# A change to a kernel

A Trainium2 kernel in raw Bass. Each change is traced through the code before it is run; then its result is given, and at the end why.

## The inputs

From the reference program:

~~~python
kernel_name = 'mk_conv_preact_d1_conv_nchw192_834165'
_drawn_inputs = setup_inputs
def setup_inputs(seed: int = 0):
    np.random.seed(seed)
    _w = jnp.asarray
    def _rec_inputs():
        import jax
        import jax.numpy as jnp
        _gk = jax.random.key(seed)
        x = -0.000357 + 1 * jax.random.normal(jax.random.fold_in(_gk, 1), (32, 192, 56, 56), jnp.float32)
        return x
    x = _rec_inputs()
    def _L0_conv_setup():
        import jax, jax.numpy as jnp
        import numpy as np
        B, CIN, H, W = (32, 192, 56, 56)
        COUT, K, PAD, STRIDE = (192, 3, 1, 1)
        key = jax.random.key(seed)
        k1, k2 = jax.random.split(key, 2)
        x = jax.random.normal(k1, (B, CIN, H, W), dtype=jnp.float32)
        weight = jax.random.normal(k2, (COUT, CIN * K * K), dtype=jnp.float32) * 0.02
        bias = jnp.zeros((COUT,), dtype=jnp.float32)
        return {'x': x, 'weight': weight, 'bias': bias}
    _L0_conv_all = _L0_conv_setup()
    _L0_conv_in = {k: v for k, v in _L0_conv_all.items() if k in ('weight', 'bias', )}
    del _L0_conv_all
    return {
        "x": x,
        "L0_conv_weight": _L0_conv_in["weight"],
        "L0_conv_bias": _L0_conv_in["bias"],
    }
def setup_inputs(seed=0):
    import zlib
    import numpy as np
    out = dict(_drawn_inputs(seed))
    spreads = {'L0_conv_bias': (0.0, 0.1)}
    factors = {}
    for name, (base, spread) in spreads.items():
        noise = np.random.default_rng([zlib.crc32(name.encode()), seed]).standard_normal(out[name].shape)
        drawn = base * np.exp(spread * noise) if base else spread * noise
        out[name] = jnp.asarray(drawn.astype(out[name].dtype))
    for name, factor in factors.items():
        out[name] = (out[name] * factor).astype(out[name].dtype)
    return out
~~~

## The kernel

This version passes the check below. Parts that the changes do not touch are left out, as marked.

~~~python
from contextlib import ExitStack
import numpy as np
import concourse.bass as bass
from concourse import mybir
F32 = mybir.dt.float32
F16 = mybir.dt.float16
BF16 = mybir.dt.bfloat16
I32 = mybir.dt.int32
ALU = mybir.AluOpType
ACT = mybir.ActivationFunctionType
AX = mybir.AxisListType
P = 128
IMAGES, CH, H, W = 32, 192, 56, 56
REST = CH - P
GROUPS, EPS = 32, 1e-5
# ... lines 16 to 18 left out
PAIRS = IMAGES // 2
OUT = 4
POINTS = OUT + 2
TILES = (4, 3, 4, 3)
STEPS = len(TILES)
FIRST_ROW = [OUT * sum(TILES[:j]) for j in range(STEPS)]
MAXT = max(TILES)
WP = W + 2
assert OUT * sum(TILES) == H
SLOT = {1: 0, 3: 1, 2: 2, 4: 3, 0: 4, 5: 5}
STAGES, CHAINS = POINTS // 2, 2
A, B, R = 0, 1, 2
V_SCALE = 32.0
# ... lines 32 to 34 left out
FORWARD = {R: 0, A: 1, B: 2}
# ... lines 36 to 41 left out
def preact_conv(nc, x, w_rows, w_cols, bias, matrices, identity, out):
    with ExitStack() as ctx:
        def sb(name, shape, dt=F32):
            return ctx.enter_context(nc.sbuf_tensor(name, shape, dt))
        def sem(name):
            return ctx.enter_context(nc.semaphore(name))
        xt = sb("xt", [P, 2, 3, H + 2, W])
        diff = sb("diff", [P, MAXT, OUT, W])
        quad = sb("quad", [P, MAXT, 2, W])
        v = sb("v", [P, MAXT, POINTS, W])
        va = sb("va", [P, 2, 2, 2, MAXT, POINTS, WP], F16)
        vr = sb("vr", [P, 2, MAXT, POINTS, WP], F16)
# ... lines 54 to 60 stand in the diff
        us = sb("us", [P, POINTS, CH], F16)
        mats = sb("mats", [P, 4, P])
        ident = sb("ident", [P, P])
        ones = sb("ones", [P, P])
        zeros = sb("zeros", [P, W])
        biases = sb("biases", [P, 2])
        unscale = sb("unscale", [P, 2])
        scales = sb("scales", [P, 4, 2])
        diag = sb("diag", [P, 2, P])
        row_scale = sb("row_scale", [P, CH])
        unread = sb("unread", [P, H * W], BF16)
# ... lines 72 to 94 stand in the diff
        WIDE = TAPS * CH
        wr = [flat[:, i * WIDE:(i + 1) * WIDE] for i in (0, 1)]
        wc = [flat[:, i * WIDE:(i + 1) * WIDE].rearrange("p (i k o) -> p i k o", i=3, k=KX)
              for i in (2, 3)]
        PLANE = KX * CH
        u = [flat[:, at:at + 4 * PLANE].rearrange("p (s n) -> p s n", s=4) for at in (0, 4 * WIDE)]
        low_rest = st[:, 1].rearrange("p i a t s c -> p (i a t s c)")[:, 0:POINTS * PLANE]\
            .rearrange("p (s k o) -> p s k o", s=POINTS, k=KX)
        ps = ctx.enter_context(nc.psum_tensor("ps", [P, 8, 512], F32))
        STAT = 3 * CHAINS
        x_loaded = [[sem(f"x_loaded{p}{t}") for t in range(3)] for p in range(2)]
        rows_loaded = sem("rows_loaded")
        cols_loaded = [sem("cols_loaded0"), sem("cols_loaded1")]
        ident_loaded = sem("ident_loaded")
        const_loaded = sem("const_loaded")
        cleared = sem("cleared")
        set_dve = sem("set_dve")
        diag_ready = sem("diag_ready")
        spread_out = sem("spread_out")
        weights_summed = sem("weights_summed")
        planes_ready = sem("planes_ready")
# ... lines 116 to 134 stand in the diff
        low_ready = [sem(f"low_ready{t}") for t in range(3)]
        stacked = [[sem(f"stacked{p}{i}") for i in (0, 1)] for p in (0, 1)]
        products = sem("products")
        copied = [sem(f"copied{t}") for t in range(3)]
        halved = sem("halved")
        rowed = [sem(f"rowed{t}") for t in range(3)]
        finished = [sem(f"finished{t}") for t in range(3)]
        y_stored = [[sem(f"y_stored{p}{t}") for t in range(3)] for p in range(2)]
# ... lines 143 to 149 stand in the diff
            g0, g2 = (wc[c][:, i].rearrange("p k o -> p (k o)") for i in (0, 2))
            for slots, planes, f in ((slice(0, 4, 2), u[c][:, 0:4:2], -1.0 / 6),
                                     (slice(1, 4, 2), u[c][:, 1:4:2], 1.0 / 24),
                                     (SLOT[0], g0, 0.25), (SLOT[5], g2, 0.125)):
                to = "p s k o -> p s (k o)" if isinstance(slots, slice) else "p k o -> p (k o)"
                yield high_[:, slots].rearrange(to), low_[:, slots].rearrange(to), planes, f
        block = ctx.enter_context(nc.Block())
        @block.sync
        def _(sp):
            def load(first, par, t):
                if t != R:
                    sp.dma_start(xt[:, par, t, 1:H + 1],
                                 x[bass.ds(first + t, 1), 0:P].rearrange("n c h w -> (n c) h w"))\
                      .then_inc(x_loaded[par][t], 16)
                else:
                    for i in (0, 1):
                        sp.dma_start(xt[i * REST:(i + 1) * REST, par, R, 1:H + 1],
                                     x[bass.ds(first + i, 1), P:CH].rearrange("n c h w -> (n c) h w"))\
                          .then_inc(x_loaded[par][R], 16)
            def store(first, par, t, j):
                rows = slice(FIRST_ROW[j], FIRST_ROW[j] + OUT * TILES[j])
                held = slice(rows.start + 1, rows.stop + 1)
                if t != R:
                    sp.dma_start(out[bass.ds(first + t, 1), 0:P, rows].rearrange("n c h w -> (n c) h w"),
                                 xt[:, par, t, held]).then_inc(y_stored[par][t], 16)
                else:
                    for i in (0, 1):
                        sp.dma_start(out[bass.ds(first + i, 1), P:CH, rows].rearrange("n c h w -> (n c) h w"),
                                     xt[i * REST:(i + 1) * REST, par, t, held]).then_inc(y_stored[par][t], 16)
            def stack(j, sp_):
                n = TILES[j] * POINTS * WP
                for i in (0, 1):
                    mine = slice(i * REST, (i + 1) * REST)
                    high = vr[mine, 0].rearrange("p t s c -> p (t s c)")
                    low = vr[mine, 1].rearrange("p t s c -> p (t s c)")
                    s1 = st[:, sp_, i, 0].rearrange("p t s c -> p (t s c)")
                    s2 = st[:, sp_, i, 1].rearrange("p t s c -> p (t s c)")
                    sp.dma_start(s1[0:REST, 0:n], high[:, 0:n]).then_inc(stacked[sp_][i], 16)
                    sp.dma_start(s1[REST:P, 0:n], low[:, 0:n]).then_inc(stacked[sp_][i], 16)
                    sp.dma_start(s2[0:REST, 0:n], high[:, 0:n]).then_inc(stacked[sp_][i], 16)
                    sp.dma_start(s2[REST:P, 0:n - 1], high[:, 1:n]).then_inc(stacked[sp_][i], 16)
            sp.dma_start(wr[0], w_rows[0:P]).then_inc(rows_loaded, 16)
            for i in (0, 1):
                sp.dma_start(wr[1][i * REST:(i + 1) * REST], w_rows[P:CH]).then_inc(rows_loaded, 16)
            sp.dma_start(ident[:], identity).then_inc(ident_loaded, 16)
            sp.dma_start(wc[0], w_cols[0:P]).then_inc(cols_loaded[0], 16)
            for t in (A, B, R):
                load(0, 0, t)
            for i in (0, 1):
                sp.dma_start(wc[1][i * REST:(i + 1) * REST], w_cols[P:CH]).then_inc(cols_loaded[1], 16)
            sp.dma_start(mats[:], matrices).then_inc(const_loaded, 16)
            sp.dma_start(biases[:, 0:1], bias[0:P]).then_inc(const_loaded, 16)
            for i in (0, 1):
                sp.dma_start(biases[i * REST:(i + 1) * REST, 1:2], bias[P:CH]).then_inc(const_loaded, 16)
            for par in (0, 1):
                for t in (A, B, R):
                    sp.sem_inc(y_stored[par][t], CREDIT)
            sp.wait_ge(low_ready[R], 1)
            stack(0, 0)
            sp.wait_ge(weights_ready, 1)
            def body(m, first=False, last=False):
                for par in (0, 1):
                    final = last and par == 1
                    image = 4 * m + 2 * par
                    for j in range(STEPS):
# ... lines 215 to 235 stand in the diff
                sp.wait_ge(finished[t], STEPS * PAIRS)
                store(IMAGES - 2, 1, t, STEPS - 1)
            for par in (0, 1):
                for t in (A, B, R):
                    sp.wait_ge(y_stored[par][t], STEPS * UNIT_INC[t] * (PAIRS // 2) + CREDIT)
        @block.tensor
        def _(pe):
            def average(rnd):
                src = (split_mean, split_spread)[rnd]
                for at, mats_ in ((slice(0, 2), (AA, RA)), (slice(2, 4), (AR, RR))):
# ... lines 246 to 248 left out
                mm.then_inc(moments_out, 1)
            def stage_of_products(stage, t, j):
# ... lines 251 to 253 left out
                for chain in range(CHAINS):
# ... lines 255 to 266 left out
                    for i_term, (lhs, tile_of, which, kx) in enumerate(terms):
                        for i in images:
                            at = slice(0, P) if t != R else slice(i * REST, (i + 1) * REST)
                            mm = nc.tensor.matmul(ps[at, CHAINS * t + chain, 0:n * W], lhs, tile_of(i, which, kx),
                                                  start=(stage == 0 and i_term == 0),
                                                  stop=(i_term == len(terms) - 1), skip_group_check=stage > 0)
                mm.then_inc(products, 1)
            pe.wait_ge(cleared, 1)
            pe.wait_ge(diag_ready, 1)
            nc.tensor.matmul(ps[:, 0, 0:P], ones[:], diag[:, 0], start=True, stop=True)
# ... lines 277 to 283 stand in the diff
            pe.wait_ge(weights_ready, 1)
            def body(n, last=False):
                for j in range(STEPS):
                    k = STEPS * n + j
                    for stage in range(STAGES):
                        for t in (A, B, R):
# ... lines 290 to 299 stand in the diff
                            stage_of_products(stage, t, j)
            for n in range(PAIRS):
                body(n, last=n == PAIRS - 1)
        @block.scalar
        def _(act):
            def sum_x(p, par, t, m, at):
                act.wait_ge(x_loaded[par][t], UNIT_INC[t] * (m + 1))
                act.wait_ge(summed, SUMS * p + at)
                nc.scalar.activation(unread[:], x_flat(par, t), ACT.Copy, accum_out=total[:, t:t + 1])\
# ... lines 309 to 323 stand in the diff
                to = va[:, j % 2, t, 0, 0:n] if t != R else vr[:, 0, 0:n]
                nc.scalar.mul(to[:, :, :, 1:1 + W].rearrange("p t s c -> p (t s) c"),
                              v[:, 0:n].rearrange("p t s c -> p (t s) c"), rstd[:, par, t:t + 1])\
                  .then_inc(high_ready, 1)
            def copy_stage(stage, k, t, j):
                n, c = TILES[j] * W, t // 2
                act.wait_ge(products, STEP_PRODUCTS * k + 3 * stage + t + 1)
                if stage == 0:
                    act.wait_ge(halved, 3 * k + t + 1)
                else:
# ... lines 334 to 356 stand in the diff
            act.wait_ge(weights_ready, 1)
            def body(m, first=False, last=False):
                for par in (0, 1):
                    final = last and par == 1
                    p, p_par = 2 * m + par + 1, 1 - par
                    for j in range(STEPS):
# ... lines 363 to 456 stand in the diff
            def link(ins):
# ... lines 458 to 472 stand in the diff
                nc.vector.tensor_tensor(diff[:, 0:n].rearrange("p t i c -> p (t i c)"),
                                        g[:, 2:OUT * n + 2].rearrange("p h c -> p (h c)"),
                                        g[:, 0:OUT * n].rearrange("p h c -> p (h c)"), ALU.subtract)
                d12 = g[:, 1:1 + OUT * n].rearrange("p (t i) c -> p t (i c)", i=OUT)[:, :, 0:2 * W]
                d34 = g[:, 1:1 + OUT * n].rearrange("p (t i) c -> p t (i c)", i=OUT)[:, :, 2 * W:4 * W]
                nc.vector.scalar_tensor_tensor(quad[:, 0:n].rearrange("p t i c -> p t (i c)"), d12, -4.0, d34,
                                               ALU.mult, ALU.add).then_inc(diffed, 1)
            def transform(k, t, par, j):
                n = TILES[j]
                dve.wait_ge(diffed, 3 * k + FORWARD[t] + 1)
                d01 = diff[:, 0:n, 0:2].rearrange("p t i c -> p t (i c)")
                d23 = diff[:, 0:n, 2:4].rearrange("p t i c -> p t (i c)")
                nc.vector.scalar_tensor_tensor(v[:, 0:n, 4:6].rearrange("p t i c -> p t (i c)"), d01, -4.0, d23,
                                               ALU.mult, ALU.add)
                for i, sign in ((3, ALU.add), (4, ALU.subtract)):
                    nc.vector.scalar_tensor_tensor(v[:, 0:n, SLOT[i]], diff[:, 0:n, 1], 2.0, diff[:, 0:n, 2],
                                                   ALU.mult, sign)
                nc.vector.scalar_tensor_tensor(v[:, 0:n, SLOT[1]], quad[:, 0:n, 1], mean6[:, par, t:t + 1],
                                               quad[:, 0:n, 0], ALU.add, ALU.add)
                nc.vector.tensor_tensor(v[:, 0:n, SLOT[2]], quad[:, 0:n, 1], quad[:, 0:n, 0], ALU.subtract)\
                  .then_inc(v_ready, 1)
            def low(k, t, par, j):
                n = TILES[j]
                dve.wait_ge(high_ready, 3 * k + FORWARD[t] + 1)
                src = va[:, j % 2, t] if t != R else vr
                view = lambda part_: src[:, part_, 0:n, :, 1:1 + W].rearrange("p t s c -> p (t s) c")
                nc.vector.scalar_tensor_tensor(view(1), v[:, 0:n].rearrange("p t s c -> p (t s) c"),
                                               rstd[:, par, t:t + 1], view(0), ALU.mult, ALU.subtract)\
                  .then_inc(low_ready[t], 1)
            def halve(k, t, j):
                n = TILES[j] * W
                dve.wait_ge(copied[t], STAGES * k + 3)
                nc.vector.scalar_tensor_tensor(rest[:, t, :, 0:n], prod[:, t, 0, :, 0:n], 2.0, prod[:, t, 1, :, 0:n],
                                               ALU.mult, ALU.subtract).then_inc(halved, 1)
            def rows(k, t, j):
# ... lines 508 to 529 stand in the diff
            nc.vector.memset(zeros[:], 0.0).then_inc(cleared, 1)
# ... lines 531 to 540 stand in the diff
            dve.sem_inc(halved, 3)
            dve.wait_ge(weights_summed, 2)
            link(nc.vector.tensor_scalar(scales[:, 1], scales[:, 0], LEAST, None, ALU.max))
            link(nc.vector.tensor_scalar(scales[:, 2].bitcast(I32), scales[:, 1].bitcast(I32), EXPONENT, None,
                                         ALU.bitwise_and))
            link(nc.vector.tensor_scalar(unscale[:], scales[:, 2], 1.0 / (U_SCALE * V_SCALE), None, ALU.mult))
            link(nc.vector.reciprocal(scales[:, 3], unscale[:]))
            dve.wait_ge(ident_loaded, 16)
            for c in (0, 1):
                link(nc.vector.tensor_scalar(diag[:, c], ident[:], scales[:, 3, c:c + 1], 1.0 / V_SCALE,
                                             ALU.mult, ALU.mult))
            dve.sem_inc(diag_ready, 1)
            dve.wait_ge(spread_out, 1)
            link(nc.vector.tensor_copy(row_scale[:, 0:P], ps[:, 0, 0:P]))
            link(nc.vector.tensor_copy(row_scale[:, P:CH], ps[:, 1, 0:REST]))
            def scale_weights(c):
                dve.wait_ge(cols_loaded[c], 16 * (c + 1))
                g = wc[c].rearrange("p i k o -> p (i k) o")
                link(nc.vector.tensor_tensor(g, g, row_scale[:].unsqueeze(1).to_broadcast([P, TAPS, CH]), ALU.mult))
            def transform_weights(c):
                g0, g1, g2 = (wc[c][:, i].rearrange("p k o -> p (k o)") for i in range(3))
                to = {i: u[c][:, SLOT[i]] for i in range(1, 5)}
                nc.vector.tensor_tensor(to[1], g0, g2, ALU.add)
# ... lines 564 to 571 stand in the diff
                for n, (high_, low_, planes, f) in enumerate(u_parts(c)):
                    if c == 1:
# ... lines 574 to 581 stand in the diff
            for high_, _, planes, f in u_parts(0):
                ins = nc.vector.tensor_scalar(high_, planes, f, None, ALU.mult)
            link(ins)
            weights_low_parts(0)
            scale_weights(1)
            transform_weights(1)
            dve.sem_inc(planes_ready, 1)
            weights_low_parts(1)
            for i in (0, 1):
                mine = slice(i * REST, (i + 1) * REST)
                nc.vector.tensor_copy(us[mine], low_rest[mine, :, i])
            link(nc.vector.tensor_copy(ul[:], low_rest[:, :, KX - 1]))
            dve.sem_inc(weights_ready, 1)
            dve.wait_ge(const_loaded, 64)
            dve.wait_ge(mean_ready, 1)
            for t in (R, A, B):
                if t != R:
                    dve.wait_ge(low_ready[(R, A)[t]], 1)
# ... lines 600 to 605 stand in the diff
                    p = 2 * m + par + 1
# ... lines 607 to 653 stand in the diff
                rows(STEPS * PAIRS - 1, t, STEPS - 1)
                add_x(STEPS * PAIRS - 1, t, 1, STEPS - 1)
def kernel(x, L0_conv_weight, L0_conv_bias):
    import concourse.bacc as bacc
# ... lines 658 to 673 left out
~~~

## The check

Each version is built for the chip and then run in the instruction-level simulator with its race detector on. The run must end, and the outputs must be finite and agree with the reference within bounds. A version can fail by a data race, a semaphore race, a deadlock, NaN or inf, wrong values, a read of memory that it has not written, or a refusal by the build. The simulator fills memory that was never written with NaN and refuses most reads of bytes that still belong to an earlier tile.

## Change 1, to the kernel above

~~~diff
--- before.py
+++ after.py
@@ -54,7 +54,7 @@
         st = sb("st", [P, 2, 2, 2, MAXT, POINTS, WP], F16)
         prod = sb("prod", [P, 3, STAGES, CHAINS, MAXT * W])
         rest = sb("rest", [P, 3, CHAINS, MAXT * W])
-        part = sb("part", [P, MAXT, OUT, W])
+        part = sb("part", [P, 2, MAXT, OUT, W])
         ua = sb("ua", [P, 2, POINTS, KX, CH], F16)
         ur = sb("ur", [P, POINTS, KX, CH], F16)
         ul = sb("ul", [P, POINTS, CH], F16)
@@ -72,23 +72,16 @@
         total = sb("total", [P, 3])
         neg_mean = sb("neg_mean", [P, 3])
         squares = sb("squares", [P, 3])
-        spread = sb("spread", [P, 3])
         dev = sb("dev", [P, 3])
-        neg_group = sb("neg_group", [P, 3])
-        group_mask = sb("group_mask", [P, 4])
         split_mean = sb("split_mean", [P, 4])
         split_spread = sb("split_spread", [P, 4])
-        mean4 = sb("mean4", [P, 4])
-        picked = sb("picked", [P, 4])
-        rstd4 = sb("rstd4", [P, 4])
-        ve = sb("ve", [P, 4])
-        sd = sb("sd", [P, 4])
-        r0 = sb("r0", [P, 4])
-        r1 = sb("r1", [P, 4])
-        half = sb("half", [P, 4])
-        three = sb("three", [P, 4])
-        zero = sb("zero", [P, 2])
-        per_channel = sb("per_channel", [P, 3])
+        mean = sb("mean", [P, 3])
+        mean_side = sb("mean_side", [P, 3])
+        ve = sb("ve", [P, 3])
+        sd = sb("sd", [P, 3])
+        eps = sb("eps", [P, 1])
+        r0 = sb("r0", [P, 3])
+        r1 = sb("r1", [P, 3])
         rstd = sb("rstd", [P, 2, 3])
         mean6 = sb("mean6", [P, 2, 3])
         flat = xt[:, 1, :, :, :].rearrange("p u h w -> p (u h w)")
@@ -116,19 +109,13 @@
         weights_high = sem("weights_high")
         weights_ready = sem("weights_ready")
         summed = sem("summed")
-        means_split = sem("means_split")
         moments_out = sem("moments_out")
-        means_ready = sem("means_ready")
+        centred = sem("centred")
+        mean_ready = sem("mean_ready")
         spread_ready = sem("spread_ready")
-        var_ready = sem("var_ready")
         sd_ready = sem("sd_ready")
-        inverse_ready = sem("inverse_ready")
-        stat_pool = sem("stat_pool")
-        pool_set = sem("pool_set")
+        stat_dve = sem("stat_dve")
         rstd_ready = sem("rstd_ready")
-        sp_passed = sem("sp_passed")
-        pool_passed = sem("pool_passed")
-        mean_ready = sem("mean_ready")
         diffed = sem("diffed")
         v_ready = sem("v_ready")
         high_ready = sem("high_ready")
@@ -143,7 +130,7 @@
         STACK_INC = 4 * 16
         UNIT_INC = [16, 16, 32]
         STEP_PRODUCTS = 3 * STAGES
-        SUMS = 9
+        SUMS, CENTRED = 10, 7
         CREDIT = 16
         def u_parts(c):
             high_, low_ = (ua[:, 0], ua[:, 1]) if c == 0 else (ur[:], low_rest)
@@ -215,21 +202,20 @@
                         k = 8 * m + 4 * par + j
                         if not (final and j == STEPS - 1):
                             sp.wait_ge(low_ready[R], k + 2)
-                            sp.sem_inc(sp_passed, 1)
                             if not (first and (par, j) == (0, 0)):
                                 sp.wait_ge(products, STEP_PRODUCTS * k)
-                            sp.sem_inc(sp_passed, 1)
                             stack((j + 1) % STEPS, (j + 1) % 2)
-                        if not (first and (par, j) == (0, 0)):
-                            for t in (A, B, R):
-                                sp.wait_ge(finished[t], k)
-                                sp.sem_inc(sp_passed, 1)
-                                store(image - (2 if j == 0 else 0), par if j else 1 - par, t, (j - 1) % STEPS)
-                        if j == 0 and not final:
-                            for t in (A, B, R):
-                                sp.wait_ge(y_stored[1 - par][t], STEPS * UNIT_INC[t] * (m + par) + CREDIT)
-                                sp.sem_inc(sp_passed, 1)
-                                load(image + 2, 1 - par, t)
+                        def finish(*units):
+                            if not (first and (par, j) == (0, 0)):
+                                for t in units:
+                                    sp.wait_ge(finished[t], k)
+                                    store(image - (2 if j == 0 else 0), par if j else 1 - par, t, (j - 1) % STEPS)
+                            if j == 0 and not final:
+                                for t in units:
+                                    sp.wait_ge(y_stored[1 - par][t], STEPS * UNIT_INC[t] * (m + par) + CREDIT)
+                                    load(image + 2, 1 - par, t)
+                        finish(A, B)
+                        finish(R)
             for m in range(PAIRS // 2):
                 body(m, first=m == 0, last=m == PAIRS // 2 - 1)
             for t in (A, B, R):
@@ -277,7 +263,7 @@
             nc.tensor.matmul(ps[:, 1, 0:REST], ones[0:REST], diag[0:REST, 1, 0:REST], start=True, stop=True)\
               .then_inc(spread_out, 1)
             pe.wait_ge(const_loaded, 64)
-            pe.wait_ge(means_split, 1)
+            pe.wait_ge(summed, 7)
             average(0)
             pe.wait_ge(spread_ready, 1)
             average(1)
@@ -290,10 +276,10 @@
                             if stage == 0 and t != R:
                                 pe.wait_ge(low_ready[t], k + 1)
                                 pe.wait_ge(stacked[j % 2][t], STACK_INC * (2 * n + j // 2 + 1))
-                            if (j, stage, t) == (2, 0, A) and not last:
-                                pe.wait_ge(means_split, n + 2)
+                            if (j, stage, t) == (1, 2, B) and not last:
+                                pe.wait_ge(summed, SUMS * (n + 1) + 7)
                                 average(0)
-                            if (j, stage, t) == (2, 1, B) and not last:
+                            if (j, stage, t) == (2, 1, R) and not last:
                                 pe.wait_ge(spread_ready, n + 2)
                                 average(1)
                             pe.wait_ge(copied[t], STAGES * k + stage + 1)
@@ -309,15 +295,52 @@
                   .then_inc(summed, 1)
                 act.wait_ge(summed, SUMS * p + at + 1)
                 nc.scalar.mul(neg_mean[:, t:t + 1], total[:, t:t + 1], -1.0 / (H * W)).then_inc(summed, 1)
+            def split_means(p):
+                nc.scalar.mul(split_mean[:, 0:2], total[:, 0:2], -1.0 / (H * W))
+                for i in (0, 1):
+                    mine = slice(i * REST, (i + 1) * REST)
+                    ins = nc.scalar.mul(split_mean[mine, 2 + i:3 + i], total[mine, 2:3], -1.0 / (H * W))
+                ins.then_inc(summed, 1)
             def sum_squares(p, par, t, at):
                 act.wait_ge(summed, SUMS * p + at)
                 nc.scalar.activation(unread[:], x_flat(par, t), ACT.Square, bias=neg_mean[:, t:t + 1],
                                      accum_out=squares[:, t:t + 1]).then_inc(summed, 1)
+            def centre(p, par):
+                act.wait_ge(moments_out, 2 * p + 1)
+                nc.scalar.mul(mean[:, 0:2], ps[:, STAT, 0:2], -1.0).then_inc(centred, 1)
+                for i in (0, 1):
+                    mine = slice(i * REST, (i + 1) * REST)
+                    nc.scalar.mul(mean[mine, 2:3], ps[mine, STAT, 2 + i:3 + i], -1.0).then_inc(centred, 1)
+                act.wait_ge(centred, CENTRED * p + 3)
+                nc.scalar.mul(mean_side[:], mean[:], float(W)).then_inc(centred, 1)
+                nc.scalar.mul(mean6[:, par], mean[:], 6.0)
+                for t in (R, A, B):
+                    ins = nc.scalar.activation(xt[:, par, t, 0:H + 2:H + 1],
+                                               zeros[:].unsqueeze(1).to_broadcast([P, 2, W]),
+                                               ACT.Identity, bias=mean[:, t:t + 1])
+                ins.then_inc(mean_ready, 1)
+                act.wait_ge(centred, CENTRED * p + 4)
+                for t in (A, B, R):
+                    nc.scalar.activation(dev[:, t:t + 1], neg_mean[:, t:t + 1], ACT.Square,
+                                         bias=mean_side[:, t:t + 1], scale=float(W)).then_inc(centred, 1)
             def x_flat(par, t):
                 return xt[:, par, t, 1:H + 1].rearrange("p h w -> p (h w)")
+            def split_spreads(p):
+                act.wait_ge(summed, SUMS * p + 10)
+                act.wait_ge(centred, CENTRED * (p + 1))
+                for t, mine, at in ((A, slice(0, P), 0), (B, slice(0, P), 1),
+                                    (R, slice(0, REST), 2), (R, slice(REST, P), 3)):
+                    ins = nc.scalar.activation(split_spread[mine, at:at + 1], squares[mine, t:t + 1], ACT.Identity,
+                                               bias=dev[mine, t:t + 1])
+                ins.then_inc(spread_ready, 1)
             def deviation(p):
-                act.wait_ge(var_ready, p + 1)
-                nc.scalar.activation(sd[:], ve[:], ACT.Sqrt).then_inc(sd_ready, 1)
+                act.wait_ge(moments_out, 2 * p + 2)
+                for at, mine, col in ((slice(0, 2), slice(0, P), slice(0, 2)),
+                                      (slice(2, 3), slice(0, REST), slice(2, 3)),
+                                      (slice(2, 3), slice(REST, P), slice(3, 4))):
+                    ins = nc.scalar.activation(sd[mine, at], ps[mine, STAT + 1, col], ACT.Sqrt,
+                                               bias=eps[mine], scale=1.0 / (H * W))
+                ins.then_inc(sd_ready, 1)
             def high(k, t, par, j):
                 n = TILES[j]
                 act.wait_ge(v_ready, 3 * k + FORWARD[t] + 1)
@@ -334,23 +357,23 @@
                     act.wait_ge(rowed[t], k + 1)
                 nc.scalar.mul(prod[:, t, stage, :, 0:n], ps[:, CHAINS * t:CHAINS * (t + 1), 0:n], unscale[:, c:c + 1])\
                   .then_inc(copied[t], 1)
-            act.wait_ge(cleared, 1)
+            act.wait_ge(cleared, 7)
             nc.scalar.activation(sd[:, 0:1], ones[:, 0:1], ACT.Sqrt)
             act.wait_ge(rows_loaded, 48)
             for c in (0, 1):
                 nc.scalar.activation(wr[c], wr[c], ACT.Abs, accum_out=scales[:, 0, c:c + 1]).then_inc(weights_summed, 1)
             sum_x(0, 0, A, 0, 0)
             sum_x(0, 0, B, 0, 2)
-            sum_squares(0, 0, A, 4)
-            sum_x(0, 0, R, 0, 5)
-            sum_squares(0, 0, B, 7)
-            sum_squares(0, 0, R, 8)
+            sum_x(0, 0, R, 0, 4)
+            split_means(0)
+            for t in (A, B, R):
+                sum_squares(0, 0, t, 7 + t)
+            centre(0, 0)
+            split_spreads(0)
             act.wait_ge(planes_ready, 1)
             for high_, _, planes, f in u_parts(1):
                 nc.scalar.mul(high_, planes, f).then_inc(weights_high, 1)
             deviation(0)
-            act.wait_ge(cleared, 4)
-            act.wait_ge(const_loaded, 64)
             act.wait_ge(rstd_ready, 1)
             for t in (R, A, B):
                 high(0, t, 0, 0)
@@ -363,94 +386,46 @@
                         k = 8 * m + 4 * par + j
                         ahead = not (final and j == STEPS - 1)
                         jn, par_n = (j + 1) % STEPS, (par + (j + 1) // STEPS) % 2
-                        copy_stage(0, k, A, j)
+                        stats = j if not final else None
+                        if stats == 2:
+                            centre(p, p_par)
                         if ahead:
                             if jn == 0:
                                 act.wait_ge(rstd_ready, p + 1)
                             for i in (0, 1):
                                 act.wait_ge(stacked[j % 2][i], STACK_INC * (4 * m + 2 * par + j // 2 + 1))
                             high(k + 1, R, par_n, jn)
-                        if j == 1 and not final:
+                        copy_stage(0, k, A, j)
+                        if stats == 1:
                             sum_x(p, p_par, B, m + par, 2)
-                        if j == 2 and not final:
-                            sum_squares(p, p_par, R, 8)
+                        if stats == 2:
+                            sum_squares(p, p_par, B, 8)
                         copy_stage(0, k, B, j)
                         copy_stage(0, k, R, j)
-                        if j == 1 and not final:
-                            sum_squares(p, p_par, A, 4)
                         if ahead:
                             high(k + 1, A, par_n, jn)
+                        if stats == 2:
+                            sum_squares(p, p_par, R, 9)
+                            split_spreads(p)
                         copy_stage(1, k, A, j)
+                        if stats == 1:
+                            sum_x(p, p_par, R, m + par, 4)
+                            split_means(p)
                         copy_stage(1, k, B, j)
-                        if j == 1 and not final:
-                            sum_x(p, p_par, R, m + par, 5)
+                        if stats == 2:
+                            deviation(p)
                         copy_stage(1, k, R, j)
-                        if j == 2 and not final:
-                            deviation(p)
                         if ahead:
                             high(k + 1, B, par_n, jn)
                         copy_stage(2, k, A, j)
-                        if j == 1 and not final:
-                            sum_squares(p, p_par, B, 7)
+                        if stats == 1:
+                            sum_squares(p, p_par, A, 7)
                         copy_stage(2, k, B, j)
-                        if j == 0 and not final:
+                        if stats == 0:
                             sum_x(p, p_par, A, m + par, 0)
                         copy_stage(2, k, R, j)
             for m in range(PAIRS // 2):
                 body(m, first=m == 0, last=m == PAIRS // 2 - 1)
-        @block.gpsimd
-        def _(pool):
-            CHAIN = 13
-            def link(ins, p, i):
-                ins.then_inc(stat_pool, 1)
-                pool.wait_ge(stat_pool, CHAIN * p + i)
-            def split(to, src):
-                nc.gpsimd.tensor_tensor(to[:, 0:3], src[:], group_mask[:, 0:3], ALU.mult)
-                return nc.gpsimd.tensor_tensor(to[:, 3:4], src[:, 2:3], group_mask[:, 3:4], ALU.mult)
-            def pick(to, src, p, i):
-                link(nc.gpsimd.tensor_tensor(picked[:], src[:], group_mask[:], ALU.mult), p, i)
-                nc.gpsimd.tensor_tensor(to[:, 0:2], picked[:, 0:2], zero[:], ALU.add)
-                link(nc.gpsimd.tensor_tensor(to[:, 2:3], picked[:, 2:3], picked[:, 3:4], ALU.add), p, i + 1)
-            def split_means(p):
-                pool.wait_ge(summed, SUMS * p + 7)
-                split(split_mean, neg_mean).then_inc(means_split, 1)
-            def group_spread(p, par):
-                pool.wait_ge(means_ready, p + 1)
-                pick(neg_group, mean4, p, 1)
-                pool.sem_inc(pool_passed, 1)
-                for t in (R, A, B):
-                    nc.gpsimd.tensor_scalar(xt[:, par, t, 0:H + 2:H + 1],
-                                            zeros[:].unsqueeze(1).to_broadcast([P, 2, W]),
-                                            neg_group[:, t:t + 1], None, ALU.subtract)
-                nc.gpsimd.tensor_scalar(mean6[:, par], neg_group[:], -6.0, None, ALU.mult).then_inc(mean_ready, 1)
-                link(nc.gpsimd.tensor_tensor(dev[:], neg_mean[:], neg_group[:], ALU.subtract), p, 3)
-                link(nc.gpsimd.tensor_tensor(dev[:], dev[:], dev[:], ALU.mult), p, 4)
-                pool.wait_ge(summed, SUMS * (p + 1))
-                link(nc.gpsimd.tensor_tensor(spread[:], squares[:], per_channel[:], ALU.mult), p, 5)
-                link(nc.gpsimd.tensor_tensor(spread[:], spread[:], dev[:], ALU.add), p, 6)
-                split(split_spread, spread).then_inc(spread_ready, 1)
-            def group_rstd(p, par):
-                pool.wait_ge(inverse_ready, p + 1)
-                nc.gpsimd.tensor_tensor(r1[:], ve[:], r0[:], ALU.mult)
-                link(nc.gpsimd.tensor_scalar(half[:], r0[:], 0.5 * V_SCALE, None, ALU.mult), p, 7)
-                link(nc.gpsimd.tensor_tensor(r1[:], r1[:], r0[:], ALU.mult), p, 8)
-                link(nc.gpsimd.tensor_tensor(r1[:], three[:], r1[:], ALU.subtract), p, 9)
-                link(nc.gpsimd.tensor_tensor(rstd4[:], half[:], r1[:], ALU.mult), p, 10)
-                link(nc.gpsimd.tensor_tensor(picked[:], rstd4[:], group_mask[:], ALU.mult), p, 11)
-                link(nc.gpsimd.tensor_tensor(rstd[:, par, 0:2], picked[:, 0:2], zero[:], ALU.add), p, 12)
-                link(nc.gpsimd.tensor_tensor(rstd[:, par, 2:3], picked[:, 2:3], picked[:, 3:4], ALU.add), p, 13)
-                pool.sem_inc(rstd_ready, 1)
-            def statistics(p, par):
-                split_means(p)
-                group_spread(p, par)
-                group_rstd(p, par)
-            for tile_, value in ((three, 3.0), (zero, 0.0), (per_channel, 1.0 / (H * W))):
-                nc.gpsimd.memset(tile_[:], value).then_inc(pool_set, 1)
-            pool.wait_ge(pool_set, 3)
-            pool.wait_ge(cleared, 6)
-            statistics(0, 0)
-            for p in range(1, PAIRS):
-                statistics(p, p % 2)
         @block.vector
         def _(dve):
             setup_steps = [0]
@@ -458,15 +433,27 @@
                 setup_steps[0] += 1
                 ins.then_inc(set_dve, 1)
                 dve.wait_ge(set_dve, setup_steps[0])
-            def group_means(p):
-                dve.wait_ge(moments_out, 2 * p + 1)
-                nc.vector.tensor_copy(mean4[:], ps[:, STAT, 0:4]).then_inc(means_ready, 1)
-            def group_variances(p):
+            def variances(p):
                 dve.wait_ge(moments_out, 2 * p + 2)
-                nc.vector.tensor_scalar(ve[:], ps[:, STAT + 1, 0:4], EPS, None, ALU.add).then_inc(var_ready, 1)
-            def group_inverse(p):
-                dve.wait_ge(sd_ready, p + 1)
-                nc.vector.reciprocal(r0[:], sd[:]).then_inc(inverse_ready, 1)
+                for at, mine, col in ((slice(0, 2), slice(0, P), slice(0, 2)),
+                                      (slice(2, 3), slice(0, REST), slice(2, 3)),
+                                      (slice(2, 3), slice(REST, P), slice(3, 4))):
+                    nc.vector.tensor_scalar(ve[mine, at], ps[mine, STAT + 1, col], 1.0 / (H * W), EPS,
+                                            ALU.mult, ALU.add).then_inc(stat_dve, 1)
+            def inverse(p, step):
+                par = p % 2
+                dve.wait_ge(stat_dve, 6 * p + 2 + step)
+                if step == 1:
+                    dve.wait_ge(sd_ready, p + 1)
+                    nc.vector.reciprocal(r0[:], sd[:]).then_inc(stat_dve, 1)
+                if step == 2:
+                    nc.vector.tensor_tensor(r1[:], ve[:], r0[:], ALU.mult).then_inc(stat_dve, 1)
+                if step == 3:
+                    nc.vector.scalar_tensor_tensor(r1[:], r1[:], -0.5 * V_SCALE, r0[:], ALU.mult, ALU.mult)\
+                      .then_inc(stat_dve, 1)
+                if step == 4:
+                    nc.vector.scalar_tensor_tensor(rstd[:, par], r1[:], 1.5 * V_SCALE, r0[:], ALU.add, ALU.mult)\
+                      .then_inc(rstd_ready, 1)
             def differences(k, t, par, j):
                 n, top = TILES[j], FIRST_ROW[j]
                 g = xt[:, par, t, top:top + OUT * n + 2]
@@ -508,22 +495,23 @@
                 n = TILES[j]
                 dve.wait_ge(copied[t], STAGES * k + 4)
                 dve.wait_ge(halved, 3 * k + t + 4)
-                if t != A:
-                    dve.wait_ge(finished[t - 1], k + 1)
+                if t == R:
+                    dve.wait_ge(finished[A], k + 1)
                 tiles = lambda src: src[:, 0:n * W].rearrange("p (t c) -> p t c", c=W)
                 plus1, minus2 = (tiles(prod[:, t, 1, c]) for c in (0, 1))
                 plus0, minus5 = (tiles(prod[:, t, 2, c]) for c in (0, 1))
                 minus1, plus2 = (tiles(rest[:, t, c]) for c in (0, 1))
-                nc.vector.tensor_tensor(part[:, 0:n, 0], plus0, plus2, ALU.add)
-                nc.vector.scalar_tensor_tensor(part[:, 0:n, 1], minus2, 2.0, minus1, ALU.mult, ALU.add)
-                nc.vector.scalar_tensor_tensor(part[:, 0:n, 2], plus2, 4.0, plus1, ALU.mult, ALU.add)
-                nc.vector.scalar_tensor_tensor(part[:, 0:n, 3], minus5, 8.0, minus1, ALU.mult, ALU.add)\
+                to = part[:, t % 2, 0:n]
+                nc.vector.tensor_tensor(to[:, :, 0], plus0, plus2, ALU.add)
+                nc.vector.scalar_tensor_tensor(to[:, :, 1], minus2, 2.0, minus1, ALU.mult, ALU.add)
+                nc.vector.scalar_tensor_tensor(to[:, :, 2], plus2, 4.0, plus1, ALU.mult, ALU.add)
+                nc.vector.scalar_tensor_tensor(to[:, :, 3], minus5, 8.0, minus1, ALU.mult, ALU.add)\
                   .then_inc(rowed[t], 1)
             def add_x(k, t, par, j):
                 n = TILES[j]
                 y = xt[:, par, t, FIRST_ROW[j] + 1:FIRST_ROW[j] + 1 + OUT * n].rearrange("p h w -> p (h w)")
                 dve.wait_ge(rowed[t], k + 2)
-                nc.vector.scalar_tensor_tensor(y, part[:, 0:n].rearrange("p t i c -> p (t i c)"),
+                nc.vector.scalar_tensor_tensor(y, part[:, t % 2, 0:n].rearrange("p t i c -> p (t i c)"),
                                                biases[:, t // 2:t // 2 + 1], y, ALU.add, ALU.add)\
                   .then_inc(finished[t], 1)
             nc.vector.memset(ones[:], 1.0).then_inc(cleared, 1)
@@ -531,10 +519,9 @@
             for tile_ in (va[:].rearrange("p a b c t s w -> p (a b c t s) w"),
                           vr[:].rearrange("p c t s w -> p (c t s) w")):
                 nc.vector.memset(tile_[:, :, 0:WP:WP - 1], 0.0).then_inc(cleared, 1)
-            nc.vector.memset(group_mask[:], 1.0).then_inc(cleared, 1)
-            dve.wait_ge(cleared, 5)
-            nc.vector.memset(group_mask[REST:P, 2:3], 0.0)
-            nc.vector.memset(group_mask[0:REST, 3:4], 0.0).then_inc(cleared, 1)
+            nc.vector.memset(eps[:], EPS).then_inc(cleared, 1)
+            nc.vector.memset(split_mean[:], 0.0).then_inc(cleared, 1)
+            nc.vector.memset(split_spread[:], 0.0).then_inc(cleared, 1)
             for t in (A, B, R):
                 dve.sem_inc(copied[t], 1)
                 dve.sem_inc(rowed[t], 1)
@@ -564,8 +551,6 @@
                 link(nc.vector.scalar_tensor_tensor(to[3], g2, 4.0, g0, ALU.mult, ALU.add))
                 nc.vector.tensor_tensor(to[2], to[1], g1, ALU.subtract)
                 link(nc.vector.scalar_tensor_tensor(to[4], g1, -2.0, to[3], ALU.mult, ALU.add))
-                if c == 1:
-                    group_means(0)
                 nc.vector.tensor_tensor(to[1], to[1], g1, ALU.add)
                 link(nc.vector.scalar_tensor_tensor(to[3], g1, 2.0, to[3], ALU.mult, ALU.add))
             def weights_low_parts(c):
@@ -574,8 +559,9 @@
                         dve.wait_ge(weights_high, n + 1)
                     ins = nc.vector.scalar_tensor_tensor(low_, planes, f, high_, ALU.mult, ALU.subtract)
                     if (c, n) == (1, 0):
-                        group_variances(0)
-                        group_inverse(0)
+                        variances(0)
+                        for step in (1, 2, 3, 4):
+                            inverse(0, step)
                 link(ins)
             scale_weights(0)
             transform_weights(0)
@@ -600,6 +586,7 @@
                 differences(0, t, 0, 0)
                 transform(0, t, 0, 0)
                 low(0, t, 0, 0)
+            differences(1, R, 0, 1)
             def body(m, first=False, last=False):
                 for par in (0, 1):
                     final = last and par == 1
@@ -607,47 +594,48 @@
                     for j in range(STEPS):
                         k = 8 * m + 4 * par + j
                         ahead, behind = not (final and j == STEPS - 1), not (first and (par, j) == (0, 0))
+                        further = not (final and j >= STEPS - 2)
                         following = (par + (j + 1) // STEPS) % 2, (j + 1) % STEPS
+                        second = (par + (j + 2) // STEPS) % 2, (j + 2) % STEPS
                         before = (par if j else 1 - par), (j - 1) % STEPS
+                        stats = not final and j == 2
                         if ahead:
-                            if j == STEPS - 1:
-                                dve.wait_ge(mean_ready, p + 1)
-                            differences(k + 1, R, *following)
                             transform(k + 1, R, *following)
                         if behind:
                             rows(k - 1, A, before[1])
-                        if ahead:
-                            low(k + 1, R, *following)
-                        if behind:
+                            rows(k - 1, B, before[1])
                             add_x(k - 1, A, *before)
-                        if j == 2 and not final:
-                            group_means(p)
                         if ahead:
                             differences(k + 1, A, *following)
+                            low(k + 1, R, *following)
                             transform(k + 1, A, *following)
                         if behind:
-                            rows(k - 1, B, before[1])
-                        if ahead:
-                            low(k + 1, A, *following)
-                        if behind:
                             add_x(k - 1, B, *before)
-                        if j == 2 and not final:
-                            group_variances(p)
+                            rows(k - 1, R, before[1])
                         if ahead:
                             differences(k + 1, B, *following)
-                        if behind:
-                            rows(k - 1, R, before[1])
-                        if ahead:
+                            low(k + 1, A, *following)
                             transform(k + 1, B, *following)
                         if behind:
                             add_x(k - 1, R, *before)
-                        if j == 2 and not final:
-                            group_inverse(p)
                         halve(k, A, j)
                         if ahead:
                             low(k + 1, B, *following)
+                        if stats:
+                            variances(p)
                         halve(k, B, j)
+                        if stats:
+                            inverse(p, 1)
+                            inverse(p, 2)
                         halve(k, R, j)
+                        if stats:
+                            inverse(p, 3)
+                        if further:
+                            if j == STEPS - 2:
+                                dve.wait_ge(mean_ready, p + 1)
+                            differences(k + 2, R, *second)
+                        if stats:
+                            inverse(p, 4)
             for m in range(PAIRS // 2):
                 body(m, first=m == 0, last=m == PAIRS // 2 - 1)
             for t in (A, B, R):
~~~

### Trace

1. Hunks in order.
- `part` gains a factor of 2. Tiles `mean`, `mean_side`, `eps` are new; `ve`, `sd`, `r0`, `r1` shrink to 3 columns; pool tiles go.
- Semaphores `centred`, `stat_dve` are new; `means_split`, `var_ready` and the pool ones go. `SUMS, CENTRED = 10, 7`.
- SP: `finish(A, B)`, then `finish(R)`.
- PE: `average(0)` at (1,2,B) on `summed`, `average(1)` at (2,1,R).
- ACT: `split_means`, `centre`, `split_spreads`, a new `deviation`, and a new body order.
- The gpsimd block is removed.
- DVE: `variances`, `inverse`, `part[:, t % 2]`, memsets, and a body in which R's differences run two steps ahead.

2. Space. Large tiles in bytes: xt 77952, va and st 22272 each, prod 16128, ua 13824, part 7168, ur 6912, unread 6272, vr 5568, v and rest 5376 each, diff 3584, ul and us 2304 each, mats 2048, quad 1792, others about 3.3 KB. The sum is near 204.5 KB against about 212,800 bytes, which leaves about 8 KB.

3. `summed` for one pair: sum_x A gives 1, 2; B 3, 4; R 5, 6; `split_means` 7; squares 8, 9, 10. The waits 0, 2, 4, then 7+t for A, B, R match, and the loop calls use 0, 2, 4, 7, 8, 9. `split_means` reads `total` after each sum_x has waited at+1, so the accumulators have landed. The last of its three writes carries the increment, on a FIFO engine.

4. `cleared`: ones, zeros, va, vr, eps, split_mean, split_spread make 7, and ACT waits 7 first. The unwritten halves of columns 2 and 3 are therefore zero, as the removed masks made them. The removed `const_loaded` wait on ACT guarded nothing that ACT now reads; PE and DVE keep theirs for mats and biases.

5. `centred`: mean 1, 2, 3; mean_side 4; dev 5, 6, 7. The waits 7p+3, 7p+4 and 7(p+1) cover mean, mean_side and dev. neg_mean is covered by the earlier `summed` waits. mean6 has no increment, but a later activation on the same engine gives `mean_ready`.

6. Values. ps holds the average of −m, so mean = −ps is the group mean. Border = 0 + mean and mean6 = 6·mean, as before. dev = (W·(mean − m))², which is H·W times the square because H = W; with scale 1/(H·W) the variance is right. `inverse` forms (1.5V − 0.5V·ve·r0²)·r0, the old Newton step.

7. `stat_dve`: variances 3, steps 1 to 3 one each, 6 per pair. Step s waits 6p+2+s, that is 3, 4, 5, 6 for p=0. `sd_ready` covers sd. sd is rewritten by `deviation(p)` only after ACT has waited `rstd_ready` p, which follows the DVE read.

8. Start-up order. ACT runs `centre(0)` on moments_out 1, from PE after summed 7; `split_spreads(0)` leads to moments_out 2. All this precedes ACT's `planes_ready` wait. DVE sits in `weights_low_parts(1)` on weights_high 1, then moments_out 2, then sd_ready 1 from `deviation(0)`. No cycle.

9. Middle trip, j=1 then 2. PE before (1,2,B) needs split_means, which ACT reaches after copy_stage(1,k,A); PE has finished that stage. At j=2 `centre` needs that average. Before stage 1 R, PE needs split_spreads, which ACT reaches after the stage 0 copies and high(k+1,A). `deviation` comes after copy_stage(1,k,B), already produced. These close.

10. High R now precedes copy_stage(0,k,A). It needs v_ready from `transform(k+1, R)`, first on DVE in step k, whose difference was made in step k−1. diffed: 1, 2, 3, then 4 from `differences(1, R, 0, 1)`, then 5, 6, 7; the transforms wait 4, 5, 6. The single diff and quad are refilled after their transform on the same queue. vr is guarded by the `stacked` waits.

11. Could an early difference read a row already overwritten by add_x? differences(k+2,R) reads the last row of step k+1, which `add_x(k+1, R)` changes only in step k+2. For a new pair at j=2, `mean_ready` p+1 orders loads and borders. At the end `further` stops at j ≥ 2, and `ahead` still consumes the last made.

12. part: A and R use half 0, B half 1. rows(R) keeps `finished[A]`; rows(A) follows add_x of R from the preceding step on DVE, and rows(B) follows add_x of B. The tail uses rows then add_x per unit, which also holds.

13. SP: stack first, then stores and loads of A, B, then R; each keeps `finished` and `y_stored`. The x_loaded R that sum_x awaits at j=1 depends only on step k−1 results. Border writes in `centre` reach row 0 and row 57 of a buffer whose earlier pair was stored, reloaded and summed.

14. PSUM. Bank 6 has one reader, ACT. Bank 7 is now read by ACT in `deviation` and DVE in `variances`, both gated by moments_out 2p+2. The Trainium skill's PSUM page says two engines reading one bank and quadrant at once collide. In the loop, low(k+1,B) waits for high_ready, which ACT raises after `deviation`; DVE's variances come after low. Ordered.

15. For p=0 no line orders the pair: DVE needs weights_high 1, ACT runs three more muls first. After the first increment those muls take about 1152+576+576 elements, near 2.4 µs, while DVE's one low part over 1152 elements takes near 1.35 µs before its small reads. moments_out 2 is early, since split_spreads precedes the first mul. The reads probably miss each other by roughly 0.5 µs or more, and no bytes are written in between. Whether the detector reports unordered reads is not shown.

16. Operand checks: partition starts are 0 and 64, fp32 throughout, biases are [P,1], and the stepped border output stays in dim 0 partitions.

17. Weighing: counts, values and waits close. The riskiest access is the start-up read of bank 7 by two engines; it is separated by timing, and in the loop by `high_ready`. The forecast is a pass, with a PSUM bank conflict as the main alternative.

Verdict before the run: it passes the check (chance of passing: 70 in 100).

### Result

The version failed with a data race.

~~~text
PsumBankConflict: PSUM bank conflict (core 0): Activation READ(ps) and the earlier DVE READ(ps) both use PSUM bank 7, partitions 0-31, and nothing orders them: the earlier instruction is DVE instruction #40 and engine Activation is only synchronized with DVE instructions through #37.
Prior Instruction I-26885 : DVE TensorScalarPtr out=[dt.float32@ve_set+2:[[3, 64], [1, 1]]] in=[dt.float32@ps_set+3586:[[4096, 64], [1, 1]], 0.00031887755102040814, 0.00001] op0=AluOpType.mult reverse0=False op1=AluOpType.add reverse1=False apply_transpose=False is_tensor_scalar_addr=False is_scalar_tensor_tensor=False is_tensor_tensor_scan=False negate_second_output=False  update:S[stat_dve]++1
Current Instruction I-23832 : ACT Activation wait:S[moments_out]>=2 out=[dt.float32@sd_set:[[3, 128], [1, 2]]] in=[dt.float32@ps_set+3584:[[4096, 128], [1, 2]], dt.float32@eps_set:[[1, 128], [1, 1]], 0.00031887755102040814, 0] func=ActivationFunctionType.Sqrt 
~~~

## Trying a fix

Step 15 found it: for p=0 nothing orders the message's DVE TensorScalarPtr, instruction #40 in `variances(0)`, against ACT's Sqrt in `deviation(0)`. Both read bank 7, partitions 0-31; ACT is synchronized only through #37. `variances` must wait for `sd_ready`.

~~~diff
--- before.py
+++ after.py
@@ -435,4 +435,5 @@
                 dve.wait_ge(set_dve, setup_steps[0])
             def variances(p):
+                dve.wait_ge(sd_ready, p + 1)
                 dve.wait_ge(moments_out, 2 * p + 2)
                 for at, mine, col in ((slice(0, 2), slice(0, P), slice(0, 2)),
~~~

The last Sqrt of `deviation(p)` raises `sd_ready`, so every DVE read of bank 7 now follows ACT's reads. At start-up, ACT reaches `deviation(0)` once `planes_ready` is raised, which DVE does earlier, so no cycle forms. In the loop `low(k + 1, B)` already follows `deviation`. No count or space changes. What remains is a fault later in the reordered body that this early stop hid. Chance of passing: 86 in 100.

The patched version failed with a data race.

~~~text
RaceCondition: Single-core race (core 0)
WRITE(diff) without proper synchronization with prior op READ(diff) which is DVE instruction #78, but this WRITE is only synchronized with DVE instructions through #77.
Prior Instruction I-26946 : DVE TensorScalarPtr wait:S[diffed]>=4 out=[dt.float32@v_set+224:[[1344, 128], [336, 3], [1, 112]]] in=[dt.float32@diff_set:[[896, 128], [224, 3], [1, 112]], -4, dt.float32@diff_set+112:[[896, 128], [224, 3], [1, 112]]] op0=AluOpType.mult reverse0=False op1=AluOpType.add reverse1=False apply_transpose=False is_tensor_scalar_addr=False is_scalar_tensor_tensor=True is_tensor_tensor_scan=False negate_second_output=False 
Current Instruction I-26951 : DVE TensorTensor out=[dt.float32@diff_set:[[896, 128], [1, 672]]] in=[dt.float32@xt_set+1008:[[19488, 128], [1, 672]], dt.float32@xt_set+896:[[19488, 128], [1, 672]]] op=AluOpType.subtract 
~~~

### A second try, on top of the first

The first fault is gone: no bank 7 report remains, and one that it hid now shows. The prior DVE #78 is the first op of `transform(1, R)`, reading `diff`; its wait, `diffed` >= 4, covers only #77. The current TensorTensor, rows from 1008 and 896 of `xt`, is `differences(1, A, ...)`, refilling `diff`. The change moved `low(k + 1, R)` behind it; its `high_ready` wait, raised by ACT after `v_ready`, used to show that transform ended. At k=0 no `add_x` stands between. `differences(k + 1, B)` has the same slip behind `transform(k + 1, A)` in every step, and `transform(k + 1, A)` and `transform(k + 1, B)` overwrite `v` with no wait that covers the preceding `low`. Each `low` has to precede the next `differences`; this order supplies all four and needs no semaphore.

~~~diff
--- before.py
+++ after.py
@@ -608,6 +608,6 @@
                             add_x(k - 1, A, *before)
                         if ahead:
+                            low(k + 1, R, *following)
                             differences(k + 1, A, *following)
-                            low(k + 1, R, *following)
                             transform(k + 1, A, *following)
                         if behind:
@@ -615,6 +615,6 @@
                             rows(k - 1, R, before[1])
                         if ahead:
+                            low(k + 1, A, *following)
                             differences(k + 1, B, *following)
-                            low(k + 1, A, *following)
                             transform(k + 1, B, *following)
                         if behind:
~~~

`high_ready` now covers the transform before `diff` and `quad` are refilled, and the next `diffed` wait covers `low` before `v` is rewritten. `differences(k + 2, R)` already follows `low(k + 1, B)`. The counts stay in the order R, A, B, and ACT's high of R or A needs neither moved difference, so no cycle appears. `part`, `rest` and the `stat_dve` chain recount clean; a further hidden race is the main risk. Chance of passing: 84 in 100.

The patched version passed the check.

The pass shows that the two patches together close both faults; it was not run on a chip. The first orders the two readers of bank 7. The second puts a wait between each reader of `diff`, `quad` or `v` and the overwrite; whether a chip would go wrong without it is not shown. The first patch makes `inverse`'s `sd_ready` wait redundant. The reordering gives back what the change did in issuing the differences of A and B ahead of the `high_ready` waits of R and A; its B hunk was not tested alone. The second try says that ACT's high of A needs neither moved difference, but it does need `differences` of A. That call still comes before `low` of A waits, and high of R needs neither, so no cycle forms. In the second cause, "rows from 1008 and 896" are element offsets: with rows of 56 they are rows 18 and 16.

## Why change 1 failed

The Trainium skill's PSUM page says that two engines on one bank and quadrant at once collide, reads against reads included, with mostly wrong data. A shared wait on the producer orders each reader after the TensorE write, but not one reader against the other. Before the change DVE alone read this bank: it added `EPS`, wrote `ve`, and ACT took its root from SBUF after `var_ready`. A chip is exposed if the reads overlap; whether they would is not run.

The second run adds a rule for a single engine. The check does not accept queue order alone between one compute instruction's read and another's later overwrite of the same tile. A wait or an explicit drain has to cover the reader, and a wait on the increment of a later compute instruction of the same engine does cover it.

The trace in hindsight. Step 15 reached the pair and then let it go. It wrote that "no line orders the pair", estimated that the reads "probably miss each other by roughly 0.5 µs", and added "no bytes are written in between". An estimated gap is not an ordering. The absence of a write is no defence either: the PSUM page cited in step 14 counts a ScalarE read with a VectorE read as a collision. That rule pointed to a failure before the run, yet step 17 ranked this unordered pair below a pass.

Step 14's loop argument holds: `high(k + 1, B, par_n, jn)` follows `deviation(p)` on ACT, and DVE's `low(k + 1, B, *following)` waits for it before `variances(p)`.

Step 10 passed over the second fault. It accepted that `diff` and `quad` "are refilled after their transform on the same queue", which the second run refused. Listing the waits between each transform and the next refill, at the first step as well, would have shown the gap. The patched version puts `low` of R and of A back in those gaps. The trace never asked which wait covers `low`'s read of `v` before the next transform overwrites it, so step 17's "counts, values and waits close" was false for `diff`, `quad` and `v` as well as for bank 7.

To carry over. When a change lets a second engine read a PSUM bank in the same 32-partition quadrant, find a wait that orders the two readers, in the start-up code as well as in the loop. A shared wait on the producer, or an estimated time gap, does not order them. When a change reorders compute calls on one engine, check that a wait or an explicit drain still covers each reader before its tile is overwritten; place in the queue alone does not pass the check.
